# Attention residual add and rotated high-part copy moved from VectorE to TensorE and ScalarE

A Trainium2 kernel in raw Bass, reviewed for correctness before it was run.

## The reference

~~~python
import numpy as np
import jax
import jax.numpy as jnp
def _softmax(x, axis=-1):
    return jax.nn.softmax(x, axis=axis)
def _gelu(x):
    return jax.nn.gelu(x, approximate=True)
def _silu(x):
    return jax.nn.silu(x)
def _sigmoid(x):
    return jax.nn.sigmoid(x)
def _layernorm(x, axis=-1, eps=1e-05):
    m = jnp.mean(x, axis=axis, keepdims=True)
    v = jnp.var(x, axis=axis, keepdims=True)
    return (x - m) / jnp.sqrt(v + eps)
def _scatter_add(tgt, idx, src, axis=0):
    return tgt.at[idx].add(src)
def _segment_sum(src, seg, n):
    return jax.ops.segment_sum(src, seg, n)
kernel_name = 'mk_macaron_d1_jaxref_r8_de7a00'
def setup_inputs(seed: int=0):
    np.random.seed(seed)
    _w = jnp.asarray
    def _L0_attn_setup():
        import jax, jax.numpy as jnp
        import numpy as np
        B, S, E, H = (2, 256, 128, 16)
        HD = E // H
        def _rope_tables(seq_len, head_dim, dtype=jnp.float32):
            i = jnp.arange(head_dim // 2, dtype=dtype)
            angles = jnp.power(jnp.asarray(10000.0, dtype), 2.0 * i / head_dim)
            theta = jnp.arange(seq_len, dtype=dtype)[:, None] * angles[None, :]
            cos = jnp.cos(theta)[None, :, None, :]
            sin = jnp.sin(theta)[None, :, None, :]
            return (cos, sin)
        def _apply_rope(t, cos, sin):
            tr, ti = (t[..., 0::2], t[..., 1::2])
            out_r = tr * cos - ti * sin
            out_i = tr * sin + ti * cos
            return jnp.stack([out_r, out_i], axis=-1).reshape(t.shape)
        key = jax.random.key(seed)
        ks = jax.random.split(key, 5)
        x = jax.random.normal(ks[0], (B, S, E), dtype=jnp.float32)
        w_q = jax.random.normal(ks[1], (H * HD, E), dtype=jnp.float32) * 0.02
        w_k = jax.random.normal(ks[2], (H * HD, E), dtype=jnp.float32) * 0.02
        w_v = jax.random.normal(ks[3], (H * HD, E), dtype=jnp.float32) * 0.02
        w_o = jax.random.normal(ks[4], (E, H * HD), dtype=jnp.float32) * 0.02
        return {'x': x, 'w_q': w_q, 'w_k': w_k, 'w_v': w_v, 'w_o': w_o}
    _L0_attn_in = _L0_attn_setup()
    def _L0_ffn_setup():
        import jax, jax.numpy as jnp
        import numpy as np
        D = 128
        H = 512
        E = 8
        B = 2
        T = 256
        LN_EPS = 1e-05
        def _layer_norm(r, gamma, beta):
            mu = jnp.mean(r, axis=-1, keepdims=True)
            var = jnp.mean(jnp.square(r - mu), axis=-1, keepdims=True)
            return (r - mu) * jax.lax.rsqrt(var + LN_EPS) * gamma + beta
        key = jax.random.key(seed)
        ks = jax.random.split(key, 9)
        s_in = 1.0 / np.sqrt(D)
        s_hid = 1.0 / np.sqrt(H)
        x = jax.random.normal(ks[0], (B, T, D), dtype=jnp.float32)
        Wg = jax.random.uniform(ks[1], (D, E), jnp.float32, -s_in, s_in)
        bg = jax.random.uniform(ks[2], (E,), jnp.float32, -s_in, s_in)
        W1 = jax.random.uniform(ks[3], (E, D, H), jnp.float32, -s_in, s_in)
        b1 = jax.random.uniform(ks[4], (E, H), jnp.float32, -s_in, s_in)
        W2 = jax.random.uniform(ks[5], (E, H, D), jnp.float32, -s_hid, s_hid)
        b2 = jax.random.uniform(ks[6], (E, D), jnp.float32, -s_hid, s_hid)
        gamma = jnp.ones((D,), jnp.float32)
        beta = jnp.zeros((D,), jnp.float32)
        return {'x': x, 'Wg': Wg, 'bg': bg, 'W1': W1, 'b1': b1, 'W2': W2, 'b2': b2, 'gamma': gamma, 'beta': beta}
    _L0_ffn_in = _L0_ffn_setup()
    _d = {'L0_attn_x': _L0_attn_in['x'], 'L0_attn_w_q': _L0_attn_in['w_q'], 'L0_attn_w_k': _L0_attn_in['w_k'], 'L0_attn_w_v': _L0_attn_in['w_v'], 'L0_attn_w_o': _L0_attn_in['w_o'], 'L0_ffn_Wg': _L0_ffn_in['Wg'], 'L0_ffn_bg': _L0_ffn_in['bg'], 'L0_ffn_W1': _L0_ffn_in['W1'], 'L0_ffn_b1': _L0_ffn_in['b1'], 'L0_ffn_W2': _L0_ffn_in['W2'], 'L0_ffn_b2': _L0_ffn_in['b2'], 'L0_ffn_gamma': _L0_ffn_in['gamma'], 'L0_ffn_beta': _L0_ffn_in['beta']}
    _x0 = _d['L0_attn_x']
    _d['L0_attn_x'] = jax.random.normal(jax.random.fold_in(jax.random.key(seed), 1), (8, 256, 128), dtype=_x0.dtype)
    del _x0
    return _d
def reference(L0_attn_x, L0_attn_w_q, L0_attn_w_k, L0_attn_w_v, L0_attn_w_o, L0_ffn_Wg, L0_ffn_bg, L0_ffn_W1, L0_ffn_b1, L0_ffn_W2, L0_ffn_b2, L0_ffn_gamma, L0_ffn_beta):
    def _L0_attn_ref(x, w_q, w_k, w_v, w_o):
        import jax, jax.numpy as jnp
        import numpy as np
        B, S, E, H = (2, 256, 128, 16)
        HD = E // H
        def _rope_tables(seq_len, head_dim, dtype=jnp.float32):
            i = jnp.arange(head_dim // 2, dtype=dtype)
            angles = jnp.power(jnp.asarray(10000.0, dtype), 2.0 * i / head_dim)
            theta = jnp.arange(seq_len, dtype=dtype)[:, None] * angles[None, :]
            cos = jnp.cos(theta)[None, :, None, :]
            sin = jnp.sin(theta)[None, :, None, :]
            return (cos, sin)
        def _apply_rope(t, cos, sin):
            tr, ti = (t[..., 0::2], t[..., 1::2])
            out_r = tr * cos - ti * sin
            out_i = tr * sin + ti * cos
            return jnp.stack([out_r, out_i], axis=-1).reshape(t.shape)
        b, s, _ = x.shape
        q = (x @ w_q.T).reshape(b, s, H, HD)
        k = (x @ w_k.T).reshape(b, s, H, HD)
        v = (x @ w_v.T).reshape(b, s, H, HD)
        cos, sin = _rope_tables(s, HD, x.dtype)
        q = _apply_rope(q, cos, sin)
        k = _apply_rope(k, cos, sin)
        att = jnp.einsum('bqhd,bkhd->bhqk', q, k) / jnp.sqrt(jnp.asarray(HD, x.dtype))
        att = jax.nn.softmax(att, axis=-1)
        y = jnp.einsum('bhqk,bkhd->bqhd', att, v).reshape(b, s, H * HD)
        return y @ w_o.T
    def _L0_ffn_ref(x, Wg, bg, W1, b1, W2, b2, gamma, beta):
        import jax, jax.numpy as jnp
        import numpy as np
        D = 128
        H = 512
        E = 8
        B = 2
        T = 256
        LN_EPS = 1e-05
        def _layer_norm(r, gamma, beta):
            mu = jnp.mean(r, axis=-1, keepdims=True)
            var = jnp.mean(jnp.square(r - mu), axis=-1, keepdims=True)
            return (r - mu) * jax.lax.rsqrt(var + LN_EPS) * gamma + beta
        logits = jnp.einsum('btd,de->bte', x, Wg) + bg
        top2_vals, top2_idx = jax.lax.top_k(logits, 2)
        scores = jax.nn.softmax(top2_vals, axis=-1)
        onehot = jax.nn.one_hot(top2_idx, E, dtype=x.dtype)
        combine = jnp.einsum('btk,btke->bte', scores, onehot)
        h = jnp.einsum('btd,edh->bteh', x, W1) + b1[None, None]
        h = jax.nn.gelu(h, approximate=False)
        y = jnp.einsum('bteh,ehd->bted', h, W2) + b2[None, None]
        out = jnp.einsum('bted,bte->btd', y, combine)
        return _layer_norm(x + out, gamma, beta)
    x = L0_attn_x
    x = x + 0.5 * _L0_ffn_ref(_layernorm(x, axis=-1), L0_ffn_Wg, L0_ffn_bg, L0_ffn_W1, L0_ffn_b1, L0_ffn_W2, L0_ffn_b2, L0_ffn_gamma, L0_ffn_beta)
    x = x + _L0_attn_ref(_layernorm(x, axis=-1), L0_attn_w_q, L0_attn_w_k, L0_attn_w_v, L0_attn_w_o)
    x = x + 0.5 * _L0_ffn_ref(_layernorm(x, axis=-1), L0_ffn_Wg, L0_ffn_bg, L0_ffn_W1, L0_ffn_b1, L0_ffn_W2, L0_ffn_b2, L0_ffn_gamma, L0_ffn_beta)
    return x
_drawn_inputs = setup_inputs
def setup_inputs(seed=0):
    import zlib
    import numpy as np
    out = dict(_drawn_inputs(seed))
    spreads = {'L0_ffn_gamma': (1.0, 0.2), 'L0_ffn_beta': (0.0, 0.1)}
    factors = {'L0_attn_w_q': 8.0,
     'L0_attn_w_k': 8.0,
     'L0_attn_w_v': 8.0,
     'L0_attn_w_o': 8.0,
     'L0_ffn_bg': 3.427,
     'L0_ffn_b1': 6.882,
     'L0_ffn_b2': 5.068}
    for name, (base, spread) in spreads.items():
        noise = np.random.default_rng([zlib.crc32(name.encode()), seed]).standard_normal(out[name].shape)
        drawn = base * np.exp(spread * noise) if base else spread * noise
        out[name] = jnp.asarray(drawn.astype(out[name].dtype))
    for name, factor in factors.items():
        out[name] = (out[name] * factor).astype(out[name].dtype)
    return out
~~~

## The kernel before

This version passed the check below.

Parts that the change does not touch are left out, as marked.

~~~python
from contextlib import ExitStack
import concourse.bass as bass
import numpy as np
from concourse import mybir
F32 = mybir.dt.float32
F32R = mybir.dt.float32r
U32 = mybir.dt.uint32
ALU = mybir.AluOpType
ACT = mybir.ActivationFunctionType
AX = mybir.AxisListType
P = 128
BATCH, SEQ, D = 8, 256, 128
HEADS, HD = 16, 8
EXPERTS, HID = 8, 512
LN_EPS = 1e-5
TOKENS = BATCH * SEQ
TILES = TOKENS // P
GT = 4
GROUPS = TILES // GT
CH = HID // P
BT = SEQ // P
HG = 4
SLOT = P // HG
TU = 16
SU = 8
SCALE = HD ** -0.5
M0, M1 = 6, 7
STEPS = 8
MAX_BUF, EXP_BUF = 2, 1
EXP_BANK = 2 * MAX_BUF
PICKS, TABLES, PHASES = 2, 2, 2
PAIRS = TILES // 2
SLOTS = PICKS * TILES + EXPERTS - 1
EARLY = (9, 13)
FIRST_DONE = (17, 23)
EARLY_PAIRS = (4, 5)
ROOM = TILES * P + P
SPARE = (EXPERTS - 1) * P
SROWS = EXPERTS * ROOM + SPARE
ROW = D + 1
KEY = 256
ORDERS = 2 * EXPERTS
XB, YB, PB = 8, 4, 4
X_BANK, H_BANK, G_BANK, Y_BANK = 0, 1, 2, 3
SECOND_G = 5
ONE_G = 32
FIRST_UNIT = GROUPS
UNITS = FIRST_UNIT + BATCH
FRONT = GT - 1
CONSTS_SET = 12
SCHED_STEPS = (23, 20, 23, 19)
SCHED_FRONT = (12, 11)
SCHED_AT = tuple(sum(SCHED_STEPS[:k]) for k in range(4))
GATE_STEPS = 5
POOL_SUMS = 3
CONSTS = dict(bg=EXPERTS, iota8=EXPERTS, iota=SLOTS, round=ORDERS, room=EXPERTS, step=ORDERS, prow=1,
# ... lines 57 to 105 left out
def build(nc, x, w1, w2, b, consts, rank_mats, ids, fill, watt, rope, sel, out):
    with ExitStack() as ctx:
        def sb(name, shape, dt=F32):
            return ctx.enter_context(nc.sbuf_tensor(name, shape, dt))
        def sem(name):
            return ctx.enter_context(nc.semaphore(name))
        ps = ctx.enter_context(nc.psum_tensor("ps", [P, 8, 512], F32))
        sorted_x = nc.dram_tensor("sorted_x", [SROWS, ROW], F32, kind="Internal").ap()
        expert_y = nc.dram_tensor("expert_y", [PICKS * TOKENS + SROWS, D], F32, kind="Internal").ap()
# ... lines 115 to 261 left out
        block = ctx.enter_context(nc.Block())
        def tiles(g, n=GT):
            return bass.ds(g * n, n)
        @block.sync
        def _(sp):
# ... lines 267 to 274 left out
            def refill():
                for e in range(EXPERTS):
                    rows = slice(e * ROOM, (e + 1) * ROOM)
                    sp.dma_start(sorted_x[rows, :], fill[rows, :]).then_inc(refilled, 16)
            def table_ready(k):
                phase, part = k // TABLES, k % TABLES
# ... lines 281 to 315 left out
            for part, rows in enumerate((b1_hi, b1_lo)):
                sp.wait_ge(b1_steps, part + 1)
                for e in range(EXPERTS):
                    sp.dma_start((w1_hi, w1_lo)[part][P - 1:P, e, :].bitcast(F32),
                                 rows[e:e + 1, :].bitcast(F32)).then_inc(b1_moved, 16)
            sp.wait_ge(w_split, 3)
            table_ready(0)
            load_rows(0, 0, 8)
            sp.wait_ge(w_split, EXPERTS)
            sp.dma_start(sel_raw, sel).then_inc(att_loaded, 16)
            sp.dma_start(wa[:, :, :].rearrange("p a m -> p (a m)"), watt).then_inc(att_loaded, 16)
            write_padding()
            load_rows(0, 8, EARLY[0])
# ... lines 329 to 367 left out
        def _(gp):
            def att_rstd(i):
                _, var_ready, rstd_ready = att_norm
                gp.wait_ge(var_ready, i + 1)
                gp.tensor_tensor(rstd[:, :], mv[:, :, 1], eps[:, 0:BT], ALU.add).then_inc(rstd_ready, 1)
                gp.wait_ge(rstd_ready, 2 * i + 1)
                gp.tensor_tensor(rstd[:, :], rstd[:, :], neg_half[:, 0:BT], ALU.pow).then_inc(rstd_ready, 1)
            def pre_rstd(u):
                first, many = unit_tiles(u)
                t = slice(first, first + many)
                gp.wait_ge(var_ready, u + 1)
                gp.tensor_tensor(frstd[:, t], fmv[:, t, 1], eps[:, 0:many], ALU.add).then_inc(rstd_ready, 1)
                gp.wait_ge(rstd_ready, 2 * u + 1)
                gp.tensor_tensor(frstd[:, t], frstd[:, t], neg_half[:, 0:many], ALU.pow).then_inc(rstd_ready, 1)
            def post_rstd_of(i):
                gp.wait_ge(post_var, i + 1)
                gp.tensor_tensor(prstd[:, i % 2, :], pmv[:, i % 2, :, 1], eps[:, 0:BT], ALU.add).then_inc(post_rstd, 1)
                gp.wait_ge(post_rstd, 2 * i + 1)
                gp.tensor_tensor(prstd[:, i % 2, :], prstd[:, i % 2, :], neg_half[:, 0:BT], ALU.pow)\
# ... lines 387 to 412 left out
            def add_beta(phase, g):
                gp.wait_ge(ln_done, g + 1 if phase == 0 else FIRST_UNIT + 2 * g + 2)
                gp.tensor_tensor(x_tok[:, tiles(g), :], x_tok[:, tiles(g), :],
                                 bet.unsqueeze(1).broadcast_to([P, GT, D]), ALU.add).then_inc(beta_added, 1)
            def low_rotated(b, p):
                gp.wait_ge(rot_hi_done, b + 1)
                gp.tensor_tensor(rot_lo[:, p, :, :], rot, rot_hi[:, p, :, :].bitcast(F32),
                                 ALU.subtract).then_inc(rot_ready, 1)
            def weighted_sums(b):
# ... lines 422 to 431 left out
                gp.wait_ge(pool_summed, at + 2)
                gp.tensor_tensor(got[:, 0, :, :], got[:, 0, :, :], got[:, 1, :, :], ALU.add).then_inc(pool_summed, 1)
            def scatter_y(n):
                gp.wait_ge(y_done, n + 1)
# ... lines 436 to 546 left out
        def _(pe):
# ... lines 548 to 555 left out
            def transpose_x(u):
# ... lines 557 to 561 left out
                for t in range(many):
                    mm = pe.transpose(ps[:, bank, col + t * P:col + (t + 1) * P], rows1[:, first + t, 0:D], ident)
                mm.then_inc(xt_filled, 1)
            def router(u):
                many = unit_tiles(u)[1]
# ... lines 567 to 570 left out
                for t in range(many):
                    mm = pe.matmul(ps[:, bank, col + t * EXPERTS:col + (t + 1) * EXPERTS], x_t[:, t * P:(t + 1) * P],
                                   wg_sb, start=True, stop=True)
                mm.then_inc(logits_filled, 1)
            def rank(u):
                many = unit_tiles(u)[1]
# ... lines 577 to 591 left out
            def totals(k):
# ... lines 593 to 597 left out
                pe.matmul(ps[:, bank, col:col + wide * EXPERTS].rearrange("p (s e) -> p s e", s=wide), ones_r[:, :],
                          chosen[:, through + 1 - wide:through + 1, :], start=True, stop=True).then_inc(total_filled, 1)
            def fold_w(e):
                pe.wait_ge(b_loaded, 48)
                pe.wait_ge(w_loaded[e], 32)
                if e >= 4:
                    pe.wait_ge(w_split, e - 3)
                pe.matmul(ps[:, e % 4, :], fold, w_raw[:, 0, e, :], start=True, stop=True).then_inc(w_folded, 1)
            def head():
                pe.wait_ge(consts_set, 4)
# ... lines 608 to 635 left out
            def turn_rows(n):
                pe.wait_ge(x_row_loaded[n % XB], 16 * (n // XB + 1))
                if n >= 1:
                    pe.wait_ge(bx_lo_done, n)
                pe.transpose(ps[:, X_BANK, 0:P], x_row(n, slice(0, D)), ident).then_inc(bx_filled, 1)
            def up(n, e):
                if n >= 1:
# ... lines 643 to 648 left out
                pe.matmul(o, bx_hi, lo, start=False, stop=False)
                pe.matmul(o, bx_lo, hi, start=False, stop=True).then_inc(h_filled, 1)
            def turn_g(n):
                s = n % 2
# ... lines 653 to 657 left out
                for c in range(CH):
                    mm = pe.transpose(ps[:, g_bank(n), c * P:(c + 1) * P], g_full[:, s, c * P:(c + 1) * P], ident)
                mm.then_inc(gt_filled, 1)
            def down(n, e):
                s = n % 2
# ... lines 663 to 716 left out
            def a_transpose_x(b):
                pe.wait_ge(a_ln_done, b + 1)
                for t in range(BT):
                    mm = pe.transpose(ps[:, M1, t * P:(t + 1) * P], xn[:, t, :], ident[:, :])
                mm.then_inc(a_xt_filled, 1)
            def project(p, first_w, bank):
                for m in range(2):
                    mm = pe.matmul(ps[:, bank, m * SEQ:(m + 1) * SEQ], wa[:, first_w + m, :], ax[:, p, :],
                                   start=True, stop=True)
                return mm
            def qk(b, p, bank=M1):
                pe.wait_ge(ax_ready, b + 1)
                project(p, 0, bank).then_inc(qk_filled, 1)
            def qk_swapped(b, p, bank=M1):
                pe.wait_ge(cos_done, b + 1)
                project(p, 2, bank).then_inc(qks_filled, 1)
            def values(b, p, bank=M1):
                for t in range(BT):
                    rows = slice(t * P, (t + 1) * P)
                    mm = pe.matmul(ps[:, bank, rows], ax[:, p, rows], wa[:, 4, :], start=True, stop=True)
                mm.then_inc(v_filled, 1)
            def place(b, p, g, bank):
                if g == 0:
                    pe.wait_ge(rot_ready, b + 1)
                for m in range(2):
                    o = ps[:, bank, m * SEQ:(m + 1) * SEQ]
                    pe.matmul(o, sel_r[:, 2 * m, g, :], rot_hi[:, p, m, :], start=True, stop=False)
                    mm = pe.matmul(o, sel_r[:, 2 * m + 1, g, :], rot_lo[:, p, m, :], start=False, stop=True)
                mm.then_inc(sel_filled, 1)
            def scores_part(p, u, gg, bank):
                pair, t, jp = u // 4, u // 2 % 2, (u + 1) % 2
# ... lines 748 to 796 left out
            def place_shifted(b, p, pair, bank=M0):
                pe.wait_ge(max_done, SU * b + 4 * pair + 4 + MAX_BUF)
                for gg in range(2):
# ... lines 800 to 803 left out
                    pe.matmul(ps[:, bank, at:at + SEQ], sel_r[:, 1, g, :], rot_lo[:, p, 0, :],
                              start=False, stop=False, skip_group_check=True)
                    for t in range(BT):
                        mm = pe.matmul(ps[:, bank, at + t * P:at + (t + 1) * P],
                                       shift[:, t * 512 + g * P:t * 512 + (g + 1) * P], minus_eye_r[:, :],
                                       start=False, stop=(t == BT - 1), skip_group_check=True)
                mm.then_inc(qs_filled, 1)
            def weigh(b, p, pair):
                pe.wait_ge(exp_done, STEPS * b + 4 * pair + 4 + EXP_BUF)
                for gg in range(2):
                    for t in range(BT):
                        for j in range(4):
                            h = 4 * (2 * pair + gg) + j
                            mm = pe.matmul(ps[SLOT * j:SLOT * (j + 1), M0 + pair, gg * SEQ:(gg + 1) * SEQ],
                                           v4[:, p, t, h, :], prob[:, 8 * pair + 4 * t + j, gg * SEQ:(gg + 1) * SEQ],
                                           start=(t == 0), stop=(t == BT - 1))
                mm.then_inc(pv_filled, 1)
            def turn_y(b, t):
                pe.wait_ge(y4_ready, 2 * b + 2)
                for g in range(HG):
                    mm = pe.transpose(ps[:, M1 - t, g * P:(g + 1) * P], y4[:, g, t * P:(t + 1) * P], ident[:, :])
                mm.then_inc(yq_filled, 1)
            def transpose_y(b, bank=M0):
                pe.wait_ge(y_ready, 2 * b + 2)
                for t in range(BT):
                    mm = pe.transpose(ps[:, bank, t * P:(t + 1) * P], y_tok[:, t, :], ident[:, :])
                mm.then_inc(yt_filled, 1)
            def project_out(b, bank=M0):
                pe.wait_ge(yt_ready, b + 1)
                for t in range(BT):
                    rows = slice(t * P, (t + 1) * P)
                    mm = pe.matmul(ps[:, bank, rows], yt[:, rows], wa[:, 5, :], start=True, stop=True)
                mm.then_inc(o_filled, 1)
            def batch(b, p, tail=True, place_next=True, project_next=True):
                q, last = 1 - p, not place_next
                step(b, p, 0, place_next)
                if last:
                    pe.wait_ge(v_ready, BATCH)
                if tail:
                    weigh(b - 1, q, 1)
                if place_next:
                    place(b + 1, q, 2, M0)
                step(b, p, 1, place_next)
                if last:
                    pe.wait_ge(max_done, MAX_BUF + SU * BATCH)
                    keep_busy(Y_BANK, 2)
                if tail:
                    turn_y(b - 1, 0)
                if place_next:
                    pe.wait_ge(qk4_ready, 4 * b + 7)
# ... lines 854 to 857 left out
                if last:
                    keep_busy(Y_BANK, 4)
                if tail:
                    pe.wait_ge(qs_ready, 2 * b + 2)
                    turn_y(b - 1, 1)
                if place_next:
                    if tail:
                        scores_owned(b + 1, 3)
                        keep_busy(2 * (3 % MAX_BUF), 2)
# ... lines 867 to 904 left out
                if tail and not last:
                    pe.wait_ge(att_done, b + 1)
                if b >= 2 and not last:
                    pe.wait_ge(gate_steps, GATE_STEPS * (FIRST_UNIT + b - 2) + 1)
# ... lines 909 to 1013 left out
        def _(act):
            def copy_x(u):
# ... lines 1016 to 1019 left out
                act.wait_ge(xt_filled, u + 1)
                act.activation(x_t[:, 0:wide], ps[:, bank, col:col + wide], ACT.Copy).then_inc(xt_copied, 1)
            def second_rows(q):
                r = q % PAIRS
# ... lines 1024 to 1027 left out
            def split_high(e):
# ... lines 1029 to 1031 left out
                act.wait_ge(w_folded, e + 1)
                act.activation(w1_hi[0:P - 1, e, :], ps[0:P - 1, e % 4, :], ACT.Copy).then_inc(w_hi_done, 1)
            def head():
                copy_x(0)
# ... lines 1036 to 1039 left out
                act.wait_ge(b_loaded, 48)
                act.activation(b1_hi, b_raw[0:EXPERTS, 0:HID], ACT.Copy).then_inc(b1_steps, 1)
                for e in range(4):
                    split_high(e)
# ... lines 1044 to 1052 left out
            def rows_high(n):
                act.wait_ge(bx_filled, n + 1)
                if n >= 1:
                    act.wait_ge(h_filled, n)
                act.activation(bx_hi, ps[:, X_BANK, 0:P], ACT.Copy).then_inc(bx_hi_done, 1)
            def pick(n):
                phase, i = n // SLOTS, n % SLOTS
# ... lines 1060 to 1089 left out
                    if s >= 1:
                        g_high(n0 + s - 1)
                    if s + 1 < SLOTS:
                        pick(n0 + s + 1)
                    if phase == 0:
                        beside_first(s)
                    else:
                        beside_second(s)
                    if phase == 0 and s == SLOTS - 1:
                        act.activation(act_pad[:, :], neg_half[:, 0:1], ACT.Exp)
            def a_copy_x(b, p):
                act.wait_ge(a_xt_filled, b + 1)
                act.activation(ax[:, p, :], ps[:, M1, 0:SEQ], ACT.Copy).then_inc(ax_ready, 1)
            def copy_values(b, p, bank=M1):
                act.wait_ge(v_filled, b + 1)
                act.activation(v4[:, p, :, :, 0:HD],
                               ps[:, bank, 0:SEQ].rearrange("p (t h c) -> p t h c", t=BT, h=HEADS),
                               ACT.Copy).then_inc(v_ready, 1)
            def copy_placed(b, p, g, bank):
                act.wait_ge(sel_filled, 4 * b + g + 1)
                act.activation(qk4[:, p, g, :, :], ps[:, bank, :].rearrange("p (m n) -> p m n", m=2),
                               ACT.Identity, bias=shift_row[:, :]).then_inc(qk4_ready, 1)
            def copy_shifted(b, pair, bank=M0):
                act.wait_ge(qs_filled, 2 * b + pair + 1)
                act.activation(qs4[:, 2 * pair:2 * pair + 2, :],
                               ps[:, bank, :].rearrange("p (g n) -> p g n", g=2), ACT.Copy).then_inc(qs_ready, 1)
            def exps(b, v):
                at = EXP_BANK + 2 * (v % EXP_BUF)
                act.wait_ge(t_filled, STEPS * b + v + 1)
                act.activation(prob[:, 2 * v:2 * v + 2, :], ps[:, at:at + 2, :], ACT.Exp, scale=SCALE)\
                    .then_inc(exp_done, 1)
            def copy_weighed(b, pair):
                act.wait_ge(pv_filled, 2 * b + pair + 1)
                act.activation(y4[:, 2 * pair:2 * pair + 2, :],
                               ps[:, M0 + pair, :].rearrange("p (g n) -> p g n", g=2), ACT.Copy).then_inc(y4_ready, 1)
            def copy_y(b, bank=M0):
                act.wait_ge(yt_filled, b + 1)
                act.activation(yt[:, :], ps[:, bank, 0:SEQ], ACT.Copy).then_inc(yt_ready, 1)
            def batch(b, p, tail=True, place_next=True, project_next=True):
                q = 1 - p
                exps(b, 0)
                if tail:
                    copy_weighed(b - 1, 1)
                if place_next:
                    copy_placed(b + 1, q, 2, M0)
                exps(b, 1)
                copy_shifted(b, 1)
                exps(b, 2)
                if place_next:
                    copy_placed(b + 1, q, 3, M1)
                exps(b, 3)
                if b >= 2:
                    copy_x(FIRST_UNIT + b - 2)
                if project_next:
                    a_copy_x(b + 2, p)
                if tail:
                    copy_y(b - 1)
                if b >= 2:
                    second_rows(PAIRS + b - 2)
                exps(b, 4)
                exps(b, 5)
                if place_next:
                    copy_shifted(b + 1, 0)
                exps(b, 6)
                copy_weighed(b, 0)
                if place_next:
                    copy_values(b + 1, q)
                else:
                    rows_high(SLOTS)
                    pick(SLOTS)
                exps(b, 7)
                if not place_next:
                    act.activation(act_pad[:, :], neg_half[:, 0:1], ACT.Gelu)
                if project_next:
                    copy_placed(b + 2, p, 0, M1)
                    copy_placed(b + 2, p, 1, M0)
            def split_sel(half):
                act.wait_ge(att_loaded, 32)
                act.activation(sel_r[:, 2 * half:2 * half + 2, :, :].rearrange("p a g m -> p (a g m)"),
                               sel_raw[:, 1024 * half:1024 * half + 1024], ACT.Copy).then_inc(att_split, 1)
            def beside_first(s):
                if s == 0:
                    second_rows(6)
                if s == 2:
                    second_rows(7)
                if s == 9:
                    split_sel(0)
                if s == 10:
                    split_sel(1)
                if s == 28:
                    act.wait_ge(rope_loaded, 16)
                    a_copy_x(0, 0)
                if s == 30:
                    a_copy_x(1, 1)
                if s == 32:
                    copy_placed(0, 0, 0, M1)
                if s == 33:
                    copy_placed(0, 0, 1, M0)
                    copy_placed(0, 0, 2, M1)
                if s == 34:
                    copy_placed(0, 0, 3, M0)
                if s == 36:
                    act.wait_ge(ones_set, 1)
                    copy_values(0, 0, M0)
                if s == 39:
                    copy_shifted(0, 0, M1)
            def beside_second(s):
                b = BATCH - 1
                u = FIRST_UNIT + b
                if s == 0:
                    copy_weighed(b, 1)
                if s == 1:
                    copy_x(u - 1)
                    second_rows(2 * PAIRS - 2)
                if s == 2:
                    copy_y(b, M1)
                if s == 5:
                    copy_x(u)
                    second_rows(2 * PAIRS - 1)
            def attention():
                copy_placed(1, 1, 0, M1)
                copy_placed(1, 1, 1, M0)
                for s in range(YB):
                    act.wait_ge(y_scattered[s], scattered_of(0, SLOTS, s))
                for b in range(BATCH):
                    batch(b, b % 2, b > 0, b + 1 < BATCH, b + 2 < BATCH)
            act.dma_start(const[:, :], consts).then_inc(const_loaded, 16)
            act.dma_start(ids_sb[:, :, :], ids).then_inc(const_loaded, 16)
            act.dma_start(spare[:, HID + D:HID + D + P + EXPERTS + P], rank_mats).then_inc(b_loaded, 16)
            act.dma_start(b_raw[0:EXPERTS, :], b).then_inc(b_loaded, 16)
            act.dma_start(b_raw[SLOT:SLOT + EXPERTS, :], b).then_inc(b_loaded, 16)
            act.wait_ge(consts_set, 3)
            act.activation(rden[:, :], neg_half[:, :], ACT.Gelu)
            act.wait_ge(const_loaded, 32)
            head()
# ... lines 1225 to 1229 left out
        def _(vec):
# ... lines 1231 to 1249 left out
            def pre_stats(u):
# ... lines 1251 to 1253 left out
                for t in range(first, first + many):
                    vec.bn_stats(fstats[:, t, :], x_tok[:, t, :]).then_inc(stats_done, 1)
                vec.wait_ge(stats_done, stats_before(u + 1))
                vec.memset(pads[:, 0:1], 0.0)
# ... lines 1258 to 1276 left out
            def gating(u):
# ... lines 1278 to 1299 left out
                vec.tensor_tensor(members[:, u % 2, FRONT:FRONT + many, :], picks[:, u % 2, 0, 0:many, :],
                                  picks[:, u % 2, 1, 0:many, :], ALU.add).then_inc(members_set, 1)
            def add_chosen(u):
                many = unit_tiles(u)[1]
                at = sum_before(u)
                vec.wait_ge(members_set, u + 1)
                vec.tensor_reduce(member_sum[:, :],
                                  members[:, u % 2, FRONT:FRONT + many, :].bitcast(F32).rearrange("p t e -> p e t"),
                                  AX.X, ALU.add).then_inc(chosen_steps, 1)
                vec.wait_ge(chosen_steps, 2 * u + 1)
                vec.tensor_tensor(chosen[:, at + 1, :], chosen[:, at, :].bitcast(F32), member_sum[:, :], ALU.add)\
# ... lines 1311 to 1328 left out
            def rank_blocks(k):
# ... lines 1330 to 1337 left out
                if k == 1:
                    vec.tensor_tensor(pads_at[:, :], count, named["room"], ALU.add).then_inc(sched, at.up())
                vec.tensor_tensor(count_u[:, 0:wide], count, named["round"][:, 0:wide], ALU.add)\
                    .then_inc(sched, at.up())
# ... lines 1342 to 1364 left out
                vec.tensor_tensor(two[:, own], one[:, own], one[:, front - 1:front - 1 + ORDERS], ALU.add)\
                    .then_inc(sched, at.up())
                vec.tensor_tensor(jump[:, :], jump[:, :], named["step"], ALU.add).then_inc(sched, at.up())
                vec.wait_ge(sched, at.now())
                vec.tensor_tensor(one[:, own], two[:, own], two[:, front - 2:front - 2 + ORDERS], ALU.add)\
# ... lines 1370 to 1376 left out
                assert at.n == SCHED_FRONT[k % TABLES] + (k == 1)
            def list_blocks(k, first_part=True, last_part=True):
                phase, part = k // TABLES, k % TABLES
                first, many = table_slots(k)
# ... lines 1381 to 1386 left out
                if first_part:
# ... lines 1388 to 1394 left out
                    vec.wait_ge(sched, at.now())
                    vec.tensor_reduce(key_f[:, 0:many], past, AX.X, ALU.add).then_inc(sched, at.up())
                else:
                    at.n = 3
# ... lines 1399 to 1401 left out
                vec.scalar_tensor_tensor(key_u[:, slots], key_f[:, 0:many], z[:, 0:1], named["iota"][:, 0:many],
                                         ALU.add, ALU.add).then_inc(sched, at.up())
                vec.wait_ge(sched, at.now())
                vec.tensor_scalar(expert_of[:, slots], key_u[:, slots], 8, None, ALU.logical_shift_right)\
# ... lines 1406 to 1415 left out
                if part == 0:
# ... lines 1417 to 1422 left out
                    vec.tensor_tensor(order[:, 1, 0:EXPERTS], taken_by[:, 0:EXPERTS], taken_by[:, EXPERTS:ORDERS],
                                      ALU.add).then_inc(sched, at.up())
                assert before + at.n == SCHED_STEPS[k], (k, at.n)
            def shares(phase):
                vec.wait_ge(e2_ready, phase + 1)
                vec.tensor_scalar(share[:, 1, :], e2[:, :], 1.0, None, ALU.add).then_inc(share_steps, 1)
                vec.wait_ge(share_steps, 3 * phase + 1)
                vec.reciprocal(share[:, 0, :], share[:, 1, :]).then_inc(share_steps, 1)
# ... lines 1431 to 1448 left out
            def head():
# ... lines 1450 to 1454 left out
                vec.wait_ge(b_loaded, 48)
                vec.tensor_scalar(minus_eye_r[:, :], ident, -1.0, None, ALU.mult).then_inc(const_split, 1)
                vec.tensor_copy(tri_r[:, :], tri_raw).then_inc(const_split, 1)
                vec.tensor_copy(base_r[:, 0, :], base_raw).then_inc(const_split, 1)
# ... lines 1459 to 1508 left out
            def blocks(phase):
                n0 = phase * SLOTS
                rows_low(n0)
                for s in range(SLOTS + 2):
# ... lines 1513 to 1520 left out
                    else:
                        beside_second(s)
            def combine(i, sum_part=True, apply_part=True, stats_part=None):
                pool_sums = POOL_SUMS <= i < BATCH
                phase, b = i // BATCH, i % BATCH
# ... lines 1526 to 1556 left out
                if apply_part:
# ... lines 1558 to 1566 left out
                    for t in range(BT):
                        c = b * BT + t
                        op = vec.scalar_tensor_tensor(x_tok[:, c, :], got[:, 1, t, :], prstd[:, i % 2, t:t + 1],
                                                      x_tok[:, c, :], ALU.mult, ALU.add)
                    op.then_inc(x_done, 1)
            def a_norm(b, stats_part=True, apply_part=True):
                if stats_part:
                    norm_stats(lambda t: x_tile(b, t, BT), BT, att_norm, b)
                if apply_part:
                    norm_apply(lambda t: xn[:, t, :], lambda t: x_tile(b, t, BT), BT, att_norm, b)\
                        .then_inc(a_ln_done, 1)
            def rotate_cos(b, bank=M1):
                vec.wait_ge(qk_filled, b + 1)
                vec.tensor_tensor(t_cos, ps[:, bank, :].rearrange("p (m n) -> p m n", m=2),
                                  rope_sb[:, 0:1, :].broadcast_to([P, 2, SEQ]), ALU.mult).then_inc(cos_done, 1)
            def rotate_sin(b, p, bank=M1):
                vec.wait_ge(qks_filled, b + 1)
                vec.tensor_tensor(t_sin, ps[:, bank, :].rearrange("p (m n) -> p m n", m=2),
                                  rope_sb[:, 1:2, :].broadcast_to([P, 2, SEQ]), ALU.mult).then_inc(sin_done, 1)
                vec.wait_ge(sin_done, b + 1)
                if not (isinstance(b, int) and b == 0):
                    vec.wait_ge(rot_ready, b)
                vec.tensor_tensor(rot, t_cos, t_sin, ALU.add).then_inc(rot_sum, 1)
                vec.wait_ge(rot_sum, b + 1)
                vec.tensor_copy(rot_hi[:, p, :, :], rot).then_inc(rot_hi_done, 1)
            def maxima(b, *us):
                for u in us:
                    pair, t, jp = u // 4, u // 2 % 2, (u + 1) % 2
                    at = 2 * (u % MAX_BUF) if b else EXP_BANK
                    vec.wait_ge(s_filled, SU * b + u + 1)
                    vec.tensor_reduce(
                        shift_v[:, t, :, 24].rearrange("p (r g j) -> p r j g", r=2, g=2)[:, pair, 2 * jp:2 * jp + 2, :],
                        ps[:, at:at + 2, :].rearrange("p j (g n) -> p j g n", g=2),
                        AX.X, ALU.max).then_inc(max_done, 1)
            def divide(b, t):
                vec.wait_ge(yq_filled, 2 * b + t + 1)
                heads = ps[:, M1 - t, :].rearrange("p (h c) -> p h c", h=HEADS)
                if t == 1 or not (isinstance(b, int) and b == 0):
                    vec.wait_ge(y_ready, 2 * b + t)
                vec.reciprocal(rden[:, :], heads[:, :, HD]).then_inc(rden_ready, 1)
                vec.wait_ge(rden_ready, 2 * b + t + 1)
                vec.tensor_tensor(y_tok[:, t, :].rearrange("p (h c) -> p h c", h=HEADS), heads[:, :, 0:HD],
                                  rden[:, :].unsqueeze(2).broadcast_to([P, HEADS, HD]),
                                  ALU.mult).then_inc(y_ready, 1)
            def add_attention(b, bank=M0):
                vec.wait_ge(o_filled, b + 1)
                vec.tensor_tensor(x_tok[:, tiles(b, BT), :], ps[:, bank, 0:SEQ].rearrange("p (t d) -> p t d", t=BT),
                                  x_tok[:, tiles(b, BT), :], ALU.add).then_inc(att_done, 1)
            def batch(b, p, tail=True, place_next=True, project_next=True, norm=True):
                if place_next:
                    maxima(b + 1, 0)
                if b == 0:
                    combine(2, apply_part=False)
                elif project_next:
                    a_norm(b + 2, stats_part=False)
                if place_next:
                    maxima(b + 1, 1)
                if tail:
                    divide(b - 1, 0)
                if b == 0:
                    combine(2, sum_part=False)
                    vec.wait_ge(x_done, 3)
                    a_norm(2, apply_part=False)
                if place_next:
                    maxima(b + 1, 2)
                if b == 0:
                    a_norm(2, stats_part=False)
                if tail:
                    divide(b - 1, 1)
                if not place_next:
                    list_blocks(2)
                if place_next:
                    maxima(b + 1, 3)
                if b >= 3 and place_next:
                    vec.wait_ge(yt_ready, b)
                    placing(FIRST_UNIT + b - 3)
                if place_next:
                    maxima(b + 1, 4)
                if tail:
                    add_attention(b - 1, M0 if place_next else Y_BANK)
                if b >= 2:
                    logits_of(FIRST_UNIT + b - 2)
                if tail:
                    vec.wait_ge(att_done, b + 1)
                    pre_stats(FIRST_UNIT + b - 1)
                if project_next:
                    rotate_cos(b + 2)
                if place_next:
                    maxima(b + 1, 5)
                if project_next:
                    rotate_sin(b + 2, p)
                if place_next:
                    maxima(b + 1, 6)
                if b >= 2:
                    gating(FIRST_UNIT + b - 2)
                    add_chosen(FIRST_UNIT + b - 2)
                if norm:
                    combine(b + 3, apply_part=False)
                if place_next:
                    maxima(b + 1, 7)
                if norm:
                    combine(b + 3, sum_part=False)
                    vec.wait_ge(x_done, b + 4)
                    a_norm(b + 3, apply_part=False)
                if tail:
                    pre_apply(FIRST_UNIT + b - 1)
                if b == BATCH - 2:
# ... lines 1674 to 1702 left out
                    rotate_sin(1, 1, M0)
                if s == 34:
                    vec.wait_ge(shift_zeroed, 1)
                if 34 <= s < 34 + SU:
                    maxima(0, s - 34)
            def beside_second(s):
                b = BATCH - 1
                u = FIRST_UNIT + b
                if s == 0:
                    placing(u - 2)
                if s == 1:
                    divide(b, 0)
                    divide(b, 1)
                if s == 2:
                    logits_of(u - 1)
                    gating(u - 1)
                    add_chosen(u - 1)
                if s == 3:
                    add_attention(b, M1)
                    vec.wait_ge(att_done, b + 2)
                    pre_stats(u)
                if s == 4:
                    pre_apply(u)
                    placing(u - 1)
                if s == 6:
                    logits_of(u)
                    gating(u)
                    add_chosen(u)
                if s == 7:
                    placing(u)
                    rank_blocks(3)
                if s == 8:
                    list_blocks(3, last_part=False)
                if s == 9:
                    list_blocks(3, first_part=False)
                if s == 13:
                    shares(1)
# ... lines 1740 to 1747 left out
            vec.sem_inc(max_done, MAX_BUF)
            vec.sem_inc(att_done, 1)
            vec.wait_ge(const_loaded, 32)
            head()
# ... lines 1752 to 1789 left out
def fixed_columns():
    eight = np.arange(EXPERTS, dtype=np.float32)
    i = np.arange(SLOTS, dtype=np.float32)
    first = (KEY + TILES + 1) * np.tile(eight, 2)
# ... lines 1794 to 1800 left out
def kernel(L0_attn_x, L0_attn_w_q, L0_attn_w_k, L0_attn_w_v, L0_attn_w_o, L0_ffn_Wg, L0_ffn_bg, L0_ffn_W1,
# ... lines 1802 to 1820 left out
    args = {n: nc.dram_tensor(n, a.shape, mybir.dt.from_np(a.dtype), kind="ExternalInput").ap()
            for n, a in arrays.items()}
    args["out"] = nc.dram_tensor("out", (TILES, P, D), F32, kind="ExternalOutput").ap()
# ... lines 1824 to 1827 left out
~~~

## The change

The change takes work off VectorE in the attention batches. The residual is now added on TensorE, by accumulating an identity matmul of `x_tok` onto the output projection, and ScalarE copies the finished sum from PSUM back into `x_tok`. The rounded high part of the rotated q/k is also produced on ScalarE, so VectorE stops after the rotary sum. The existing semaphores `rot_sum`, `rot_hi_done`, `o_filled` and `att_done` carry the new handoffs.

~~~diff
--- before.py
+++ after.py
@@ -831,9 +831,10 @@
             def project_out(b, bank=M0):
                 pe.wait_ge(yt_ready, b + 1)
                 for t in range(BT):
                     rows = slice(t * P, (t + 1) * P)
-                    mm = pe.matmul(ps[:, bank, rows], yt[:, rows], wa[:, 5, :], start=True, stop=True)
+                    pe.matmul(ps[:, bank, rows], yt[:, rows], wa[:, 5, :], start=True, stop=False)
+                    mm = pe.matmul(ps[:, bank, rows], ident, x_tok[:, BT * b + t, :], start=False, stop=True)
                 mm.then_inc(o_filled, 1)
             def batch(b, p, tail=True, place_next=True, project_next=True):
                 q, last = 1 - p, not place_next
                 step(b, p, 0, place_next)
@@ -1104,8 +1105,15 @@
                 act.wait_ge(v_filled, b + 1)
                 act.activation(v4[:, p, :, :, 0:HD],
                                ps[:, bank, 0:SEQ].rearrange("p (t h c) -> p t h c", t=BT, h=HEADS),
                                ACT.Copy).then_inc(v_ready, 1)
+            def rotated_high(b, p):
+                act.wait_ge(rot_sum, b + 1)
+                act.activation(rot_hi[:, p, :, :], rot, ACT.Copy).then_inc(rot_hi_done, 1)
+            def copy_out(b, bank=M0):
+                act.wait_ge(o_filled, b + 1)
+                act.activation(x_tok[:, tiles(b, BT), :], ps[:, bank, 0:SEQ].rearrange("p (t d) -> p t d", t=BT),
+                               ACT.Copy).then_inc(att_done, 1)
             def copy_placed(b, p, g, bank):
                 act.wait_ge(sel_filled, 4 * b + g + 1)
                 act.activation(qk4[:, p, g, :, :], ps[:, bank, :].rearrange("p (m n) -> p m n", m=2),
                                ACT.Identity, bias=shift_row[:, :]).then_inc(qk4_ready, 1)
@@ -1146,12 +1154,16 @@
                     copy_y(b - 1)
                 if b >= 2:
                     second_rows(PAIRS + b - 2)
                 exps(b, 4)
+                if tail:
+                    copy_out(b - 1, M0 if place_next else Y_BANK)
                 exps(b, 5)
                 if place_next:
                     copy_shifted(b + 1, 0)
                 exps(b, 6)
+                if project_next:
+                    rotated_high(b + 2, p)
                 copy_weighed(b, 0)
                 if place_next:
                     copy_values(b + 1, q)
                 else:
@@ -1180,8 +1192,11 @@
                     act.wait_ge(rope_loaded, 16)
                     a_copy_x(0, 0)
                 if s == 30:
                     a_copy_x(1, 1)
+                    rotated_high(0, 0)
+                if s == 32:
+                    rotated_high(1, 1)
                 if s == 32:
                     copy_placed(0, 0, 0, M1)
                 if s == 33:
                     copy_placed(0, 0, 1, M0)
@@ -1202,8 +1217,10 @@
                     copy_x(u - 1)
                     second_rows(2 * PAIRS - 2)
                 if s == 2:
                     copy_y(b, M1)
+                if s == 3:
+                    copy_out(b, M1)
                 if s == 5:
                     copy_x(u)
                     second_rows(2 * PAIRS - 1)
             def attention():
@@ -1586,10 +1603,8 @@
                 vec.wait_ge(sin_done, b + 1)
                 if not (isinstance(b, int) and b == 0):
                     vec.wait_ge(rot_ready, b)
                 vec.tensor_tensor(rot, t_cos, t_sin, ALU.add).then_inc(rot_sum, 1)
-                vec.wait_ge(rot_sum, b + 1)
-                vec.tensor_copy(rot_hi[:, p, :, :], rot).then_inc(rot_hi_done, 1)
             def maxima(b, *us):
                 for u in us:
                     pair, t, jp = u // 4, u // 2 % 2, (u + 1) % 2
                     at = 2 * (u % MAX_BUF) if b else EXP_BANK
@@ -1607,12 +1622,8 @@
                 vec.wait_ge(rden_ready, 2 * b + t + 1)
                 vec.tensor_tensor(y_tok[:, t, :].rearrange("p (h c) -> p h c", h=HEADS), heads[:, :, 0:HD],
                                   rden[:, :].unsqueeze(2).broadcast_to([P, HEADS, HD]),
                                   ALU.mult).then_inc(y_ready, 1)
-            def add_attention(b, bank=M0):
-                vec.wait_ge(o_filled, b + 1)
-                vec.tensor_tensor(x_tok[:, tiles(b, BT), :], ps[:, bank, 0:SEQ].rearrange("p (t d) -> p t d", t=BT),
-                                  x_tok[:, tiles(b, BT), :], ALU.add).then_inc(att_done, 1)
             def batch(b, p, tail=True, place_next=True, project_next=True, norm=True):
                 if place_next:
                     maxima(b + 1, 0)
                 if b == 0:
@@ -1641,10 +1652,8 @@
                     vec.wait_ge(yt_ready, b)
                     placing(FIRST_UNIT + b - 3)
                 if place_next:
                     maxima(b + 1, 4)
-                if tail:
-                    add_attention(b - 1, M0 if place_next else Y_BANK)
                 if b >= 2:
                     logits_of(FIRST_UNIT + b - 2)
                 if tail:
                     vec.wait_ge(att_done, b + 1)
@@ -1717,9 +1726,8 @@
                     logits_of(u - 1)
                     gating(u - 1)
                     add_chosen(u - 1)
                 if s == 3:
-                    add_attention(b, M1)
                     vec.wait_ge(att_done, b + 2)
                     pre_stats(u)
                 if s == 4:
                     pre_apply(u)
~~~

## The check

The check is the build for the chip, then a run in the instruction-level simulator with its race detector on. The run must end, and the outputs must be finite and agree with the reference within bounds. The ways it can end:

A. it passes
B. a data race: two accesses to the same memory (SBUF, PSUM or DRAM) that nothing orders, a PSUM bank conflict among them
C. a semaphore race: a wait that different increments can meet, or an increment or clear that is not ordered with a wait and can change what the wait sees
D. deadlock or hang: instructions wait on each other for ever, whether the build finds the cycle, the simulator stops, or the run times out
E. NaN or inf turns up in an output or on the way
F. wrong values: finite, but they differ from the reference by more than the check allows
G. a read of memory that was never written or still holds another tile's data, or an access out of bounds
H. the build refuses the kernel: no space, an operand or instruction that the hardware rules do not allow, or a check of the builder such as low-precision accumulation
I. the chip stops the program with an error

## The review, before the run

Parts of the kernel are not shown, so some bank assignments below are inferred from the visible waits.

**Projection plus identity matmul.** `ident` as stationary operand and `x_tok[:, BT * b + t, :]` as moving operand give `x_tok` itself, in the same [token, d] layout as `yt.T @ wa[:, 5]`. `tiles(b, BT)` names the same two tiles. Each `t` closes its group before the next `start=True`, so clearing the bank's written bits loses nothing. `wa` is loaded by DMA without a bitcast and `x_tok` is plain F32, so precision should hold. Safe.

**`x_tok` ordering.** `combine` signals `x_done`. VectorE waits for it before the norm, and `a_ln_done` then reaches TensorE long before `project_out`. `copy_out` overwrites `x_tok` after `o_filled`, which follows the identity read. `pre_stats` waits for `att_done`, and `add_beta` for the second phase follows `ln_done`. Safe.

**`att_done` counts.** There is one initial `vec.sem_inc(att_done, 1)`, then one increment per `copy_out`. In batch `b` the wait for `b + 1` needs 1 + b, which is outputs 0..b-1. The last wait, `b + 2` = 9, needs all eight. The initial increment precedes everything `o_filled` depends on. Safe.

**`rot` and `rot_hi`.** `rotated_high` waits for `rot_sum`, and GpSimd waits for `rot_hi_done`. The next write of `rot` waits for `rot_ready`, which covers both readers. The older readers of `rot_hi[:, p]` on TensorE precede `qks_filled`, which VectorE saw before `rot_sum`. The removed same-engine `rot_sum` wait leaves `t_cos` reuse between batches 0 and 1 to other waits. That is a small doubt.

**Deadlock.** `copy_out` sits between `exps(b, 4)` and `exps(b, 5)`. It needs `project_out` before TensorE's seventh exp step. TensorE's `att_done` wait must also not precede step 4. The old add came after `maxima(b + 1, 4)`, which makes both plausible. `rotated_high(1, 1)` at slot 32 depends on a VectorE slot that is not shown. Some risk remains.

**Bank M0 in batches 2 to 6: least trust.** Previously VectorE ran `add_attention(b - 1, M0)` and then `logits_of(FIRST_UNIT + b - 2)`. One engine made both reads, and both came after `o_filled`.

The router's logits appear to live in M0 too. TensorE waits for `att_done` and for the first `gate_steps` increment side by side, both under `not last`. The next M0 writer that fits that condition is `place_shifted(b + 1, ...)`. `vec.wait_ge(yt_ready, b)` before `placing` has no evident data purpose. It does keep VectorE off M0 while ScalarE runs `copy_y`. The tail after the last batch also moves `copy_y` and the projection to M1 while unit work runs.

After the change, `logits_of` presumably waits only for `logits_filled`, and the `att_done` wait comes after it. ScalarE's `copy_out(b - 1, M0)` waits only for `o_filled`. Nothing orders these two reads of one bank.

VectorE has also lost its `o_filled` wait before `logits_of`. If the router is issued before `project_out`, TensorE can be writing M0 columns 0:256 while VectorE reads the logits. The lengthened projection, four matmuls instead of two, widens that window.

The Trainium skill's PSUM page says any two engines on the same bank and quadrant collide, at disjoint columns and for two reads as well. The repair would be to put the `att_done` wait before `logits_of`, provided that creates no cycle.

**Last batch and tail.** `copy_out` reads Y_BANK or M1. The next Y_BANK writer shown to need it is `down`, which follows ScalarE's later `pick`. In the tail, `vec.wait_ge(att_done, b + 2)` stays where the add was. These look ordered.

A 20%, B 60%, C 4%, D 9%, E 1%, F 3%, G 1%, H 1%, I 1%.

Forecast: B

## The result

The version failed with a data race.

~~~text
PsumBankConflict: PSUM bank conflict (core 0): DVE READ(ps) and the earlier PE WRITE(ps) both use PSUM bank 6, partitions 0-31, and nothing orders them: the earlier instruction is PE instruction #1224 and engine DVE is only synchronized with PE instructions through #1220. Two engines may not access one 2048-byte PSUM bank within the same 32-partition quadrant at the same time, reads included and whether or not their bytes overlap (here partitions 0-127 on PE and 0-127 on DVE): the bank is one single-ported RAM per partition and the hardware does not arbitrate. On trn2 the NEFF runs to completion and NRT reports TRAINIUM_NC_ERROR_TYPE_PSUM_COLLISION (NRT_EXEC_COMPLETED_WITH_ERR, code 1004), a colliding read can return corrupted data and a colliding Activation or DVE write is mostly dropped; measured for every pairing of a PE write, an Activation read or write and a DVE read or write in one block, clean across quadrants and across banks. Order the two with a semaphore wait, or put them on different banks. (neuron-cc's scheduler fences such pairs, in a pass concourse does not run; Tile serializes the accesses to each PSUM bank.)
Prior Instruction I-4874 :  PE Matmult out=[dt.float32@ps_set+3200:[[4096, 128], [1, 128]]] in=[dt.float32@x_tok_set+384:[[2048, 128], [1, 128]], dt.float32@const_set+352:[[489, 128], [1, 128]]] start_tensor_calc=False stop_tensor_calc=True tile_size=(128, 128) tile_position=(0, 0)  update:S[o_filled]++1
Current Instruction I-10607 : DVE TensorTensor wait:S[logits_filled]>=5 out=[dt.float32@logits_set:[[32, 128], [1, 16]]] in=[dt.float32@ps_set+3328:[[4096, 128], [1, 16]], dt.float32@const_set:[[489, 128], [0, 2], [1, 8]]] op=AluOpType.add  update:S[gate_steps]++1
~~~

## The repair

A later version passed the same check. Against the failing version:

~~~diff
--- before.py
+++ after.py
@@ -1648,18 +1648,19 @@
                     list_blocks(2)
                 if place_next:
                     maxima(b + 1, 3)
                 if b >= 3 and place_next:
                     vec.wait_ge(yt_ready, b)
                     placing(FIRST_UNIT + b - 3)
                 if place_next:
                     maxima(b + 1, 4)
                 if b >= 2:
+                    vec.wait_ge(att_done, b + 1)
                     logits_of(FIRST_UNIT + b - 2)
                 if tail:
                     vec.wait_ge(att_done, b + 1)
                     pre_stats(FIRST_UNIT + b - 1)
                 if project_next:
                     rotate_cos(b + 2)
                 if place_next:
                     maxima(b + 1, 5)
                 if project_next:
~~~

## Why

The fault is an ordering that disappeared together with `add_attention`. Before the change, VectorE in batch `b` first ran `add_attention(b - 1, M0 if place_next else Y_BANK)`. That function began with `vec.wait_ge(o_filled, b + 1)`, with `b` there being the argument. VectorE then ran `logits_of(FIRST_UNIT + b - 2)`. The add was arithmetic on the residual, but its wait also kept VectorE off the bank until the output projection had finished. The change deletes the call, and nothing visible takes over the wait ahead of `logits_of`.

The message can be decoded from the constants.

- **The PE write.** A PSUM bank holds 512 fp32 per partition, and 3200 = 6 · 512 + 128. That is bank 6, which is `M0`, columns 128 to 255, so `t` = 1. The operand `x_tok_set+384` is tile 3, and `BT * b + t` = 2 · 1 + 1, so this is `project_out(1)`. It is the last matmul there, the new identity matmul that carries `S[o_filled]++1`.
- **The DVE read.** 3328 = 6 · 512 + 256, the same bank at columns 256 to 271, which is two tiles of 8 experts. Its wait is `S[logits_filled]>=5`. `FIRST_UNIT` is `GROUPS` = 16 / 4 = 4, so unit 4 needs 5. `FIRST_UNIT + b - 2` = 4 gives `b` = 2.

So in batch 2 VectorE reads unit 4's logits from `M0` behind its wait on `logits_filled`, and nothing orders that read with the write of `project_out(1)` to other columns of that bank. DVE is synchronized with PE through #1220, and the offending matmul is #1224. The changed `project_out` issues four matmuls, which fits a router placed directly before it. The PE code at that point is not printed, so this placement is an inference.

The bytes are disjoint, and the values are not what the check objects to. The conflict is over one bank in the same partitions.

By the printed code there appears to be a second unordered pair: `copy_out(b - 1, M0)` on ScalarE reads the bank after `o_filled`, and nothing visible orders that read with `logits_of`. The tool did not report it, so the failing run does not settle it.

The repair adds one line, `vec.wait_ge(att_done, b + 1)`, inside `if b >= 2:` before `logits_of`. `att_done` starts at 1 and each `copy_out` adds one. At `b` = 2 the value 3 therefore means that `copy_out(0)` and `copy_out(1)` have both finished. `copy_out(1)` itself waits for `o_filled` to reach 2. One wait thus puts both the PE write and the ScalarE read before the logits read. It is a real cure and not a silenced check, because the two accesses are now ordered through a semaphore chain. For `b` ≥ 2 the later `vec.wait_ge(att_done, b + 1)` under `if tail:` becomes redundant; it still serves `b` = 1.

No other line differs. The identity matmul, `copy_out`, `rotated_high` and the removed `rot_hi` copy all stay, so the passing run clears them as far as this check goes. It also shows that the earlier wait creates no deadlock.

## On a chip

Yes, whenever the two accesses overlap in time. The Trainium skill's PSUM page says a TensorE write and a VectorE read on one bank and quadrant collide even at disjoint columns, ending in status 1004, and that a colliding reader mostly gets wrong data, here the router logits. Whether this timing would make them overlap on a chip is not shown.

## The review in hindsight

The forecast was right, and so were the cause and the place. The deciding step was to ask what else the deleted `add_attention` had guarded: "VectorE has also lost its `o_filled` wait before `logits_of`." The next sentence named the very pair in the tool's message, TensorE writing M0 columns 0:256 while VectorE reads the logits. The stated range, batches 2 to 6, contains the reported batch 2. The proposed remedy, an `att_done` wait before `logits_of`, is the later repair.

The review led with ScalarE's read in `copy_out` against `logits_of`. The run stopped on the PE write instead, so that pair was never reported, though the repair orders it too.

The remark that four matmuls instead of two "widens that window" is not needed for the verdict. The tool's complaint is that nothing orders the two, however long the projection takes.

The doubts about `t_cos` reuse, about a deadlock around `exps(b, 4)` and about `rotated_high(1, 1)` came to nothing, since the repaired version passes with those lines unchanged.

## What to carry to other kernels

When an operation moves from one engine to another, list the waits that leave with it, and ask which later instructions of the old engine relied on them without stating so. For PSUM, do this per bank and not per column: the Trainium skill's PSUM page counts two different engines on one bank and quadrant at once as a collision, even at disjoint columns or when both read. If the new engine signals a semaphore when it has finished with the bank, check that the old engine's next use of that bank, and not merely its next use of the result, is ordered behind that signal.
